# A change to a kernel

A Trainium2 kernel in Tile for eight cores. Each change is traced through the code before it is run; then its result is given, and at the end why.

## The inputs

From the reference program:

~~~python
kernel_name = 'mk_seq_preln_d1_jaxref_r4_62671c'
~~~

The reference program's inputs, by name, type and shape, before any split over the cores:

~~~text
L0_attn_x: bfloat16 [16, 512, 256]
L0_attn_A_log: bfloat16 [256, 16]
L0_attn_D_param: bfloat16 [256]
L0_attn_W_x: bfloat16 [96, 256]
L0_attn_W_dt: bfloat16 [256, 64]
L0_attn_b_dt: bfloat16 [256]
L0_ffn_sim_matrix: bfloat16 [256, 16]
L0_ffn_gates: bfloat16 [16]
L0_ffn_q_proj: bfloat16 [16, 256, 64]
L0_ffn_k_proj: bfloat16 [16, 256, 64]
L0_ffn_v_proj: bfloat16 [16, 256, 64]
L0_ffn_o_proj: bfloat16 [16, 64, 256]
~~~

## The kernel

This version passes the check below. Lines that stand in the diff are not repeated here, as marked.

~~~python
from concourse import mybir
import concourse.bass as bass
F = mybir.ActivationFunctionType
ALU = mybir.AluOpType
AX = mybir.AxisListType
BF = mybir.dt.bfloat16
F16 = mybir.dt.float16
F32 = mybir.dt.float32
U32 = mybir.dt.uint32
EPS = 1e-5
NS, L, D = 2, 512, 256
NT = NS * L // 128
NE, HD = 16, 64
NST = 16
def input_shard_spec():
    return {"L0_attn_x": (("core_a", "core_b", "hbm"), None, None)}
def kernel(tc, ins, outs):
    nc = tc.nc
    v, act, pe, gp = nc.vector, nc.scalar, nc.tensor, nc.gpsimd
    x_in = ins["L0_attn_x"]
    out = outs[0]
# ... lines 22 to 46 stand in the diff
        nc.scalar.dma_start(out=alog[:], in_=ins["L0_attn_A_log"].rearrange("(k p) n -> p k n", p=128))
        dpar = cst.tile([128, 2], BF, name="dpar")
        nc.scalar.dma_start(out=dpar[:], in_=ins["L0_attn_D_param"].rearrange("(k p) -> p k", p=128))
        sim = cst.tile([128, 2, NE], BF, name="sim")
        nc.scalar.dma_start(out=sim[:], in_=ins["L0_ffn_sim_matrix"].rearrange("(k p) e -> p k e", p=128))
# ... lines 52 to 69 stand in the diff
        iota = cst.tile([128, NE], F32, name="iota")
        gp.iota(iota[:], pattern=[[1, NE]], base=0, channel_multiplier=0, allow_small_or_imprecise_dtypes=True)
        nhalf = cst.tile([128, 16], F32, name="nhalf")
# ... lines 73 to 332 stand in the diff
~~~

## The check

Each version is built for the chip and then run in the instruction-level simulator with its race detector on. The run must end, and the outputs must be finite and agree with the reference within bounds. A version can fail by a data race, a semaphore race, a deadlock, NaN or inf, wrong values, a read of memory that it has not written, or a refusal by the build. The simulator fills memory that was never written with NaN and refuses most reads of bytes that still belong to an earlier tile. Tile gives a tile its slot at its first write; tiles of one tag take their slots in the order in which the code first writes them, while other ready work may be reordered; a deadlock over slots is found when the kernel is built.

## Change 1, to the kernel above

~~~diff
--- before.py
+++ after.py
@@ -22,25 +22,29 @@
     from contextlib import ExitStack
     with ExitStack() as ctx:
         cst = ctx.enter_context(tc.sbuf_pool(name="cst", bufs=1))
-        big = ctx.enter_context(tc.sbuf_pool(name="big", bufs=3))
+        shr = ctx.enter_context(tc.sbuf_pool(name="shr", bufs=1))
         big2 = ctx.enter_context(tc.sbuf_pool(name="big2", bufs=2))
         wk = ctx.enter_context(tc.sbuf_pool(name="wk", bufs=2))
         sm = ctx.enter_context(tc.sbuf_pool(name="sm", bufs=4))
         ps_b = ctx.enter_context(tc.psum_pool(name="ps_b", bufs=2))
-        ps_y = ctx.enter_context(tc.psum_pool(name="ps_y", bufs=1))
+        ps_y = ctx.enter_context(tc.psum_pool(name="ps_y", bufs=2))
         ps_p = ctx.enter_context(tc.psum_pool(name="ps_p", bufs=2))
-        ps_m = ctx.enter_context(tc.psum_pool(name="ps_m", bufs=3))
+        ps_m = ctx.enter_context(tc.psum_pool(name="ps_m", bufs=2))
         dram = ctx.enter_context(tc.tile_pool(name="dr", bufs=1, space=bass.MemoryType.DRAM))
         def bank(pool, name, dt=F32):
             n = 512 if dt == F32 else 1024
             return pool.tile([128, n], dt, name=name)
+        H16 = F16
         xs = cst.tile([128, NT, D], BF, name="xs")
-        for s in range(NS):
-            nc.sync.dma_start(out=xs[:, 4 * s:4 * s + 4, :], in_=x_in[s].rearrange("(j p) d -> p j d", p=128))
+        xv = x_in.rearrange("s (j p) d -> p j s d", p=128)
+        xsv = xs[:].rearrange("p (j s) d -> p j s d", s=2)
+        nc.sync.dma_start(out=xsv[:, 0], in_=xv[:, 0])
         wx_s = cst.tile([96, D], BF, name="wx_s")
         nc.scalar.dma_start(out=wx_s[:], in_=ins["L0_attn_W_x"][:, :])
         wdt_s = cst.tile([128, 2, 64], BF, name="wdt_s")
         nc.scalar.dma_start(out=wdt_s[:], in_=ins["L0_attn_W_dt"].rearrange("(k p) r -> p k r", p=128))
+        for j in range(1, 4):
+            nc.sync.dma_start(out=xsv[:, j], in_=xv[:, j])
         wdtT = cst.tile([65, D], BF, name="wdtT")
         nc.scalar.dma_start(out=wdtT[64:65, :], in_=ins["L0_attn_b_dt"][:].unsqueeze(0))
         alog = cst.tile([128, 2, NST], BF, name="alog")
@@ -52,18 +56,22 @@
         gat = cst.tile([128, NE], BF, name="gat")
         nc.scalar.dma_start(out=gat[:], in_=ins["L0_ffn_gates"][:].partition_broadcast(128))
         wall = cst.tile([128, 2, 3072], BF, name="wall")
-        for k in range(2):
-            dst = wall[:, k, 0:2048].rearrange("p (e s d) -> p e s d", e=NE, s=2)
-            nc.sync.dma_start(out=dst[:, :, 0, :], in_=ins["L0_ffn_q_proj"][:, k * 128:(k + 1) * 128, :].rearrange("e c d -> c e d"))
-            nc.sync.dma_start(out=dst[:, :, 1, :], in_=ins["L0_ffn_k_proj"][:, k * 128:(k + 1) * 128, :].rearrange("e c d -> c e d"))
-            dv = wall[:, k, 2048:3072].rearrange("p (e d) -> p e d", e=NE)
-            nc.sync.dma_start(out=dv, in_=ins["L0_ffn_v_proj"][:, k * 128:(k + 1) * 128, :].rearrange("e c d -> c e d"))
         wo = cst.tile([128, 8, D], BF, name="wo")
-        nc.sync.dma_start(out=wo[:], in_=ins["L0_ffn_o_proj"].rearrange("(g two) d c -> (two d) g c", two=2))
-        ones = cst.tile([128, 128], BF, name="ones")
+        def load_big():
+            for k in range(2):
+                dst = wall[:, k, 0:2048].rearrange("p (e s d) -> p e s d", e=NE, s=2)
+                cs = slice(k * 128, (k + 1) * 128)
+                nc.sync.dma_start(out=dst[:, :, 0, :], in_=ins["L0_ffn_q_proj"][:, cs, :].rearrange("e c d -> c e d"))
+                nc.sync.dma_start(out=dst[:, :, 1, :], in_=ins["L0_ffn_k_proj"][:, cs, :].rearrange("e c d -> c e d"))
+                dv = wall[:, k, 2048:3072].rearrange("p (e d) -> p e d", e=NE)
+                nc.sync.dma_start(out=dv, in_=ins["L0_ffn_v_proj"][:, cs, :].rearrange("e c d -> c e d"))
+            nc.sync.dma_start(out=wo[:], in_=ins["L0_ffn_o_proj"].rearrange("(g two) d c -> (two d) g c", two=2))
+        ones = cst.tile([128, 128], H16, name="ones")
         v.memset(ones[:], 1.0)
-        ident = cst.tile([128, 128], BF, name="ident")
+        identb = cst.tile([128, 128], BF, name="identb")
+        ident = cst.tile([128, 128], H16, name="ident")
         gp.affine_select(out=ident[:], in_=ones[:], pattern=[[-1, 128]], compare_op=ALU.is_equal, fill=0.0, base=0, channel_multiplier=1)
+        v.tensor_copy(identb[:], ident[:])
         cmask = cst.tile([128, 128], BF, name="cmask")
         gp.memset(cmask[:], 0.0)
         gp.affine_select(out=cmask[:], in_=cmask[:], pattern=[[-1, 128]], compare_op=ALU.is_ge, fill=-1e30, base=0, channel_multiplier=1)
@@ -73,260 +81,313 @@
         v.memset(nhalf[:], -0.5)
         phalf = cst.tile([128, 16], F32, name="phalf")
         v.memset(phalf[:], 0.5)
+        dlT = cst.tile([65, NS * L], H16, name="dlT")
+        gp.memset(dlT[64:65, :], 1.0)
         wxT = cst.tile([128, 2, 96], BF, name="wxT")
         pt = bank(ps_m, "misc", BF)
         for k in range(2):
-            pe.transpose(pt[:, k * 128:k * 128 + 96], wx_s[:, k * 128:(k + 1) * 128], ident[0:96, 0:96])
-        for k in range(2):
-            act.copy(wxT[:, k, :], pt[:, k * 128:k * 128 + 96])
+            pe.transpose(pt[:, k * 128:k * 128 + 96], wx_s[:, k * 128:(k + 1) * 128], identb[0:96, 0:96])
+        act.copy(wxT[:], pt[:, 0:256].rearrange("p (k c) -> p k c", k=2)[:, :, 0:96])
         pt = bank(ps_m, "misc", BF)
         for k in range(2):
-            pe.transpose(pt[0:64, k * 128:(k + 1) * 128], wdt_s[:, k, :], ident[:])
+            pe.transpose(pt[0:64, k * 128:(k + 1) * 128], wdt_s[:, k, :], identb[:])
         act.copy(wdtT[0:64, :], pt[0:64, 0:256])
-        diagD = cst.tile([128, 2, 128], BF, name="diagD")
-        for k in range(2):
-            v.tensor_scalar(diagD[:, k, :], ident[:], dpar[:, k:k + 1], None, ALU.mult)
         st = cst.tile([128, NT, 6], F32, name="st")
         mv = cst.tile([128, NT, 2], F32, name="mv")
         rs = cst.tile([128, NT], F32, name="rs")
-        xn = cst.tile([128, NT, D], BF, name="xn")
-        xnT = cst.tile([128, 2, NS * L], BF, name="xnT")
-        dlT = cst.tile([65, NS * L], BF, name="dlT")
-        v.memset(dlT[64:65, :], 1.0)
-        bcT = cst.tile([96, NS * L], BF, name="bcT")
+        xn = cst.tile([128, NT, D], H16, name="xn")
+        xnT = cst.tile([128, 2, NS * L], H16, name="xnT")
+        bcT = cst.tile([96, NS * L], H16, name="bcT")
         btd = cst.tile([128, NT, NST], F32, name="btd")
         dtT = cst.tile([128, 2, NS * L], F32, name="dtT")
-        u = cst.tile([128, NT, D], BF, name="u")
-        cbt = []
-        cdr = dram.tile([NST, NS * L], BF, name="cdr")
-        for s in range(NS):
-            sl = slice(4 * s, 4 * s + 4)
-            tl = slice(L * s, L * s + L)
-            for i in range(4 * s, 4 * s + 4):
+        u = cst.tile([128, NT, D], H16, name="u")
+        cdr = dram.tile([NST, NS * L], H16, name="cdr")
+        cbs = {}
+        def load_c(j):
+            cb = big2.tile([128, NST, 256], H16, name="cb")
+            d = nc.sync.dma_start(out=cb[:], in_=cdr[:, j * 256:j * 256 + 256].partition_broadcast(128))
+            cbs[j] = cb
+            return d
+        def prologue(i0, i1):
+            n = i1 - i0
+            for i in range(i0, i1):
                 v.bn_stats(st[:, i, :], xs[:, i, :])
                 v.bn_aggr(mv[:, i, :], st[:, i, :])
-            v.tensor_scalar(rs[:, sl], mv[:, sl, 1], EPS, None, ALU.add)
-            gp.tensor_tensor(rs[:, sl], rs[:, sl], nhalf[:, 0:4], ALU.pow)
-            for i in range(4 * s, 4 * s + 4):
+            v.tensor_scalar(rs[:, i0:i1], mv[:, i0:i1, 1], EPS, None, ALU.add)
+            gp.tensor_tensor(rs[:, i0:i1], rs[:, i0:i1], nhalf[:, 0:n], ALU.pow)
+            for i in range(i0, i1):
                 v.tensor_scalar(xn[:, i, :], xs[:, i, :], mv[:, i, 0:1], rs[:, i:i + 1], ALU.subtract, ALU.mult)
-                pt = bank(ps_m, "misc", BF)
+            for q in range(i0, i1, 2):
+                pt = bank(ps_m, "misc", H16)
+                for i in (q, q + 1):
+                    for k in range(2):
+                        pe.transpose(pt[:, k * 256 + (i - q) * 128:k * 256 + (i - q) * 128 + 128], xn[:, i, k * 128:(k + 1) * 128], ident[:])
+                act.copy(xnT[:, :, q * 128:(q + 2) * 128], pt[:, 0:512].rearrange("p (k t) -> p k t", k=2))
+            pp = bank(ps_p, "pp")
+            tl = slice(i0 * 128, i1 * 128)
+            nt = n * 128
+            for k in range(2):
+                pe.matmul(pp[0:96, 0:nt], wxT[:, k, :], xnT[:, k, tl], start=k == 0, stop=k == 1)
+            act.copy(dlT[0:64, tl], pp[0:64, 0:nt])
+            act.copy(bcT[64:96, tl], pp[64:96, 0:nt])
+            nc.sync.dma_start(out=cdr[:, tl], in_=bcT[80:96, tl])
+            pbt = bank(ps_m, "misc")
+            for i in range(i0, i1):
                 for k in range(2):
-                    pe.transpose(pt[:, k * 128:(k + 1) * 128], xn[:, i, k * 128:(k + 1) * 128], ident[:])
-                act.copy(xnT[:, :, i * 128:(i + 1) * 128], pt[:, 0:256].rearrange("p (k t) -> p k t", k=2))
-            pp = bank(ps_p, "pp")
-            for k in range(2):
-                pe.matmul(pp[0:96, :], wxT[:, k, :], xnT[:, k, tl], start=k == 0, stop=k == 1)
-            act.copy(dlT[0:64, tl], pp[0:64, :])
-            act.copy(bcT[64:96, tl], pp[64:96, :])
-            nc.sync.dma_start(out=cdr[:, tl], in_=bcT[80:96, tl])
-            for hh in range(2):
-                cbt.append((L * s + 256 * hh))
-            pbt = bank(ps_m, "misc")
-            for i in range(4 * s, 4 * s + 4):
+                    pe.matmul(pbt[:, (i - i0) * 16:(i - i0) * 16 + 16], xnT[:, k, i * 128:(i + 1) * 128], wxT[:, k, 64:80], start=k == 0, stop=k == 1)
+            act.copy(btd[:, i0:i1, :], pbt[:, 0:n * 16].rearrange("p (j n) -> p j n", n=16))
+            if n == 2:
+                pd = bank(ps_p, "pp")
                 for k in range(2):
-                    pe.matmul(pbt[:, (i % 4) * 16:(i % 4) * 16 + 16], xnT[:, k, i * 128:(i + 1) * 128], wxT[:, k, 64:80], start=k == 0, stop=k == 1)
-            act.copy(btd[:, sl, :], pbt[:, 0:64].rearrange("p (j n) -> p j n", j=4))
-            for k in range(2):
+                    pe.matmul(pd[:, k * 256:k * 256 + 256], wdtT[:, k * 128:(k + 1) * 128], dlT[:, tl], start=True, stop=True)
+                act.activation(dtT[:, :, tl], pd[:].rearrange("p (k t) -> p k t", k=2), F.Softplus)
+            else:
+                for k in range(2):
+                    pd = bank(ps_p, "pp")
+                    pe.matmul(pd[:, 0:nt], wdtT[:, k * 128:(k + 1) * 128], dlT[:, tl], start=True, stop=True)
+                    act.activation(dtT[:, k, tl], pd[:, 0:nt], F.Softplus)
+            for q in range(i0, i1, 2):
                 pd = bank(ps_p, "pp")
-                pe.matmul(pd[:], wdtT[:, k * 128:(k + 1) * 128], dlT[:, tl], start=True, stop=True)
-                act.activation(dtT[:, k, tl], pd[:], F.Softplus)
-            for i2 in range(2):
-                pd = bank(ps_p, "pp")
-                for q in range(2):
-                    i = 4 * s + 2 * i2 + q
-                    pe.matmul(pd[:, q * 256:(q + 1) * 256], dlT[:, i * 128:(i + 1) * 128], wdtT[:, :], start=True, stop=True)
-                dtt = wk.tile([128, 2, D], BF, name="dtt")
+                for i in (q, q + 1):
+                    pe.matmul(pd[:, (i - q) * 256:(i - q + 1) * 256], dlT[:, i * 128:(i + 1) * 128], wdtT[:, :], start=True, stop=True)
+                dtt = wk.tile([128, 2, D], F32, name="dtt", bufs=1)
                 act.activation(dtt[:], pd[:].rearrange("p (q d) -> p q d", q=2), F.Softplus)
-                i0 = 4 * s + 2 * i2
-                v.tensor_tensor(u[:, i0:i0 + 2, :], dtt[:], xn[:, i0:i0 + 2, :], ALU.mult)
+                v.tensor_tensor(u[:, q:q + 2, :], dtt[:], xn[:, q:q + 2, :], ALU.mult)
+        a_t = {}
+        def exps(i0, i1, k, n0, n1):
+            for n in range(n0, n1):
+                dst, off = a_t[i0]
+                if i0 == 0:
+                    act.activation(dst[:, k, :, n, 1:128], dtT[:, k, 0:256].rearrange("p (i t) -> p i t", i=2)[:, :, 1:128], F.Exp, scale=aneg[:, k, n:n + 1])
+                else:
+                    act.activation(dst[:, k, :, n, 1:128], dtT[:, k, i0 * 128:i1 * 128].rearrange("p (i t) -> p i t", i=i1 - i0)[:, :, 1:128], F.Exp, scale=aneg[:, k, n:n + 1])
+        prologue(0, 2)
         aneg = cst.tile([128, 2, NST], F32, name="aneg")
         act.activation(aneg[:], alog[:], F.Exp)
         v.tensor_scalar(aneg[:], aneg[:], -1.0, None, ALU.mult)
-        sg = cst.tile([128, NE], F32, name="sg")
-        act.activation(sg[:], gat[:], F.Tanh, scale=0.5)
-        v.tensor_scalar(sg[:], sg[:], 0.5, 0.5, ALU.mult, ALU.add)
-        sq32 = cst.tile([128, 2, NE], F32, name="sq32")
-        v.tensor_tensor(sq32[:], sim[:], sim[:], ALU.mult)
-        ones32 = cst.tile([128, 128], F32, name="ones32")
-        v.memset(ones32[:], 1.0)
-        pn = bank(ps_m, "misc")
-        for k in range(2):
-            pe.matmul(pn[:, 0:NE], ones32[:], sq32[:, k, :], start=k == 0, stop=k == 1)
-        rinve = cst.tile([128, NE], F32, name="rinve")
-        v.tensor_copy(rinve[:], pn[:, 0:NE])
-        gp.tensor_tensor(rinve[:], rinve[:], phalf[:], ALU.pow)
-        v.tensor_scalar(rinve[:], rinve[:], 1e-12, None, ALU.max)
-        v.reciprocal(rinve[:], rinve[:])
-        a_t = {}
-        def exps(s, j0, nj):
-            ag = big.tile([128, 2, 2, NST, 128], F16, name="ag")
-            for q in range(nj):
-                a_t[(s, j0 + q)] = ag[:, :, q]
-            t0 = L * s + j0 * 128
-            if j0 == 0:
-                gp.memset(ag[:, :, 0, :, 0:1], 0.0)
-            for k in range(2):
-                for n in range(NST):
-                    o = 0
-                    if j0 == 0:
-                        act.activation(ag[:, k, 0, n, 1:128], dtT[:, k, t0 + 1:t0 + 128], F.Exp, scale=aneg[:, k, n:n + 1])
-                        o = 1
-                    if nj > o:
-                        act.activation(ag[:, k, o:nj, n, :], dtT[:, k, t0 + o * 128:t0 + nj * 128].rearrange("p (j t) -> p j t", j=nj - o), F.Exp, scale=aneg[:, k, n:n + 1])
+        a0 = shr.tile([128, 2, 2, NST, 128], H16, name="a0", tag="shr")
+        a1 = cst.tile([128, 2, 6, NST, 128], H16, name="a1")
+        for i in range(2):
+            a_t[i] = (a0, i)
+        for i in range(2, NT):
+            a_t[i] = (a1, i - 2)
+        for k in range(2):
+            gp.memset(a0[:, k, :, :, 0:1], 0.0)
+            gp.memset(a1[:, k, :, :, 0:1], 0.0)
+        afirst = cst.tile([128, 2, 6, NST], F32, name="afirst")
+        d = load_c(0)
+        with tc.issue_after(d.ins):
+            load_big()
+        exps(0, 2, 0, 0, 16)
+        diagD = cst.tile([128, 2, 128], H16, name="diagD")
+        for k in range(2):
+            v.tensor_scalar(diagD[:, k, :], ident[:], dpar[:, k:k + 1], None, ALU.mult)
         ost = cst.tile([128, NT, D], BF, name="ost")
         qT = cst.tile([64, NS * L], BF, name="qT")
         kT = cst.tile([64, NS * L], BF, name="kT")
         vv = cst.tile([128, NT, HD], BF, name="vv")
-        fixs = {}
-        for s in range(NS):
-            for j in range(4):
-                i = 4 * s + j
-                if i == 0:
-                    exps(0, 0, 1)
-                    exps(0, 1, 1)
-                if i % 2 == 0 and i + 2 < NT:
-                    exps((i + 2) // 4, (i + 2) % 4, 2)
-                if i % 2 == 0:
-                    cb = big2.tile([128, NST, 256], BF, name="cb")
-                    nc.sync.dma_start(out=cb[:], in_=cdr[:, i * 128:i * 128 + 256].partition_broadcast(128))
-                dgb = wk.tile([128, NST, 128], BF, name="dgb")
-                gp.affine_select(out=dgb[:], in_=btd[:, i, :].unsqueeze(2).to_broadcast([128, NST, 128]), pattern=[[0, NST], [-1, 128]], compare_op=ALU.is_equal, fill=0.0, base=0, channel_multiplier=1)
-                yp = bank(ps_y, "yp")
-                pe.matmul(yp[:, 0:D], ident[:], xs[:, i, :], start=True, stop=False)
+        kTv = kT[:].rearrange("p (j s t) -> p j s t", s=2, t=128)
+        fixs, dgbs, yps = {}, {}, {}
+        simN = cst.tile([128, 2, NE], H16, name="simN")
+        sg = cst.tile([128, NE], F32, name="sg")
+        def ffn_consts():
+            act.activation(sg[:], gat[:], F.Tanh, scale=0.5)
+            v.tensor_scalar(sg[:], sg[:], 0.5, 0.5, ALU.mult, ALU.add)
+            sq32 = cst.tile([128, 2, NE], F32, name="sq32")
+            v.tensor_tensor(sq32[:], sim[:], sim[:], ALU.mult)
+            ones32 = cst.tile([128, 128], F32, name="ones32")
+            gp.memset(ones32[:], 1.0)
+            pn = bank(ps_m, "misc")
+            for k in range(2):
+                pe.matmul(pn[:, 0:NE], ones32[:], sq32[:, k, :], start=k == 0, stop=k == 1)
+            rinve = cst.tile([128, NE], F32, name="rinve")
+            v.tensor_copy(rinve[:], pn[:, 0:NE])
+            gp.tensor_tensor(rinve[:], rinve[:], phalf[:], ALU.pow)
+            v.tensor_scalar(rinve[:], rinve[:], 1e-12, None, ALU.max)
+            v.reciprocal(rinve[:], rinve[:])
+            for k in range(2):
+                v.tensor_tensor(simN[:, k, :], sim[:, k, :], rinve[:], ALU.mult)
+        def diag(dst, col):
+            gp.affine_select(out=dst, in_=col.unsqueeze(2).to_broadcast([128, NST, 128]), pattern=[[0, NST], [-1, 128]], compare_op=ALU.is_equal, fill=0.0, base=0, channel_multiplier=1)
+        def scan_k(tiles, k):
+            for i in tiles:
+                if k == 0:
+                    dgb = wk.tile([128, NST, 128], H16, name="dgb")
+                    diag(dgb[:], btd[:, i, :])
+                    dgbs[i] = dgb
+            hs = {i: wk.tile([128, NST, 128], H16, name="h", bufs=5) for i in tiles}
+            for g in range(4):
+                for i in tiles:
+                    ad, off = a_t[i]
+                    av = ad[:, k, off]
+                    fix = fixs.get((i, k))
+                    h = hs[i]
+                    pb = bank(ps_b, "pb")
+                    pe.matmul(pb[:], u[:, i, k * 128:(k + 1) * 128], dgbs[i][:, 4 * g:4 * g + 4, :], start=True, stop=fix is None)
+                    if fix is not None:
+                        pe.matmul(pb[:].rearrange("p (n t) -> p n t", n=4)[:, :, 0], ident[:], fix[:, 4 * g:4 * g + 4], start=False, stop=True)
+                    v.tensor_tensor_scan(h[:, 4 * g:4 * g + 4, :].rearrange("p n t -> p (n t)"), av[:, 4 * g:4 * g + 4, :].rearrange("p n t -> p (n t)"), pb[:], 0.0, ALU.mult, ALU.add)
+            for i in tiles:
+                h = hs[i]
+                if i + 2 < NT:
+                    fix = sm.tile([128, NST], H16, name="fix", bufs=6)
+                    v.tensor_tensor(fix[:].unsqueeze(2), afirst[:, k, i, :].unsqueeze(2), h[:, :, 127:128], ALU.mult)
+                    fixs[(i + 2, k)] = fix
+                if k == 0:
+                    yp = bank(ps_y, "yp")
+                    yps[i] = yp
+                    pe.matmul(yp[:, 0:D], identb[:], xs[:, i, :], start=True, stop=False)
+                    for kk in range(2):
+                        pe.matmul(yp[:, kk * 128:(kk + 1) * 128], xnT[:, kk, i * 128:(i + 1) * 128], diagD[:, kk, :], start=False, stop=False)
+                yp = yps[i]
+                hc = h
+                ct = cbs[i // 2][:, :, (i % 2) * 128:(i % 2) * 128 + 128]
+                for (e, n0, n1) in ((gp, 0, 8), (gp, 8, 16)):
+                    e.tensor_tensor(hc[:, n0:n1, :], h[:, n0:n1, :], ct[:, n0:n1, :], ALU.mult)
+                for n in range(NST):
+                    pe.matmul(yp[:, k * 128:(k + 1) * 128], hc[:, n, :], ident[:], start=False, stop=(k == 1 and n == NST - 1))
+        F_ = {}
+        def ffn_a(i):
+            yp = yps[i]
+            st2 = sm.tile([128, 6], F32, name="st2")
+            mv2 = sm.tile([128, 2], F32, name="mv2")
+            v.bn_stats(st2[:], yp[:, 0:D])
+            v.bn_aggr(mv2[:], st2[:])
+            r2 = sm.tile([128, 1], F32, name="r2")
+            v.tensor_scalar(r2[:], mv2[:, 1:2], EPS, None, ALU.add)
+            gp.tensor_tensor(r2[:], r2[:], nhalf[:, 0:1], ALU.pow)
+            x1 = wk.tile([128, D], BF, name="x1")
+            act.copy(x1[:], yp[:, 0:D])
+            xn2 = wk.tile([128, D], H16, name="xn2")
+            v.tensor_scalar(xn2[:], yp[:, 0:D], mv2[:, 0:1], r2[:], ALU.subtract, ALU.mult)
+            rn = sm.tile([128, 1], F32, name="rn")
+            v.scalar_tensor_tensor(rn[:], mv2[:, 1:2], r2[:], r2[:], ALU.mult, ALU.mult)
+            v.tensor_scalar(rn[:], rn[:], float(D), 1e-24, ALU.mult, ALU.max)
+            gp.tensor_tensor(rn[:], rn[:], nhalf[:, 0:1], ALU.pow)
+            pt = bank(ps_m, "misc", H16)
+            for k in range(2):
+                pe.transpose(pt[:, k * 128:(k + 1) * 128], xn2[:, k * 128:(k + 1) * 128], ident[:])
+            x2T = wk.tile([128, 2, 128], H16, name="x2T")
+            act.copy(x2T[:], pt[:, 0:256].rearrange("p (k t) -> p k t", k=2))
+            pl = bank(ps_m, "misc")
+            for k in range(2):
+                pe.matmul(pl[:, 0:NE], x2T[:, k, :], simN[:, k, :], start=k == 0, stop=k == 1)
+            lg = sm.tile([128, NE], F32, name="lg")
+            v.scalar_tensor_tensor(lg[:], pl[:, 0:NE], rn[:], sg[:], ALU.mult, ALU.subtract)
+            qa = wk.tile([128, 3072], BF, name="qa")
+            for c in range(6):
+                pp = bank(ps_p, "pp")
                 for k in range(2):
-                    pe.matmul(yp[:, k * 128:(k + 1) * 128], xnT[:, k, i * 128:(i + 1) * 128], diagD[:, k, :], start=False, stop=False)
-                for k in range(2):
-                    fix = fixs.get((i, k))
-                    av = a_t[(s, j)][:, k]
-                    if fix is not None:
-                        gp.memset(av[:, :, 0:1], 0.0)
-                    h = wk.tile([128, NST, 128], BF, name="h", bufs=3)
-                    for g in range(4):
-                        pb = bank(ps_b, "pb")
-                        pe.matmul(pb[:], u[:, i, k * 128:(k + 1) * 128], dgb[:, 4 * g:4 * g + 4, :], start=True, stop=j == 0)
-                        if j > 0:
-                            pe.matmul(pb[:].rearrange("p (n t) -> p n t", n=4)[:, :, 0], ident[:], fix[:, 4 * g:4 * g + 4], start=False, stop=True)
-                        v.tensor_tensor_scan(h[:, 4 * g:4 * g + 4, :].rearrange("p n t -> p (n t)"), av[:, 4 * g:4 * g + 4, :].rearrange("p n t -> p (n t)"), pb[:], 0.0, ALU.mult, ALU.add)
-                    if j < 3:
-                        fix = sm.tile([128, NST], BF, name="fix")
-                        v.tensor_tensor(fix[:].unsqueeze(2), a_t[(s, j + 1)][:, k, :, 0:1], h[:, :, 127:128], ALU.mult)
-                        fixs[(i + 1, k)] = fix
-                    hc = wk.tile([128, NST, 128], BF, name="hc", bufs=3)
-                    ct = cb[:, :, (i % 2) * 128:(i % 2) * 128 + 128]
-                    for (e, n0, n1) in ((gp, 0, 4), (gp, 4, 8), (gp, 8, 12), (v, 12, 16)):
-                        e.tensor_tensor(hc[:, n0:n1, :], h[:, n0:n1, :], ct[:, n0:n1, :], ALU.mult)
-                    for n in range(NST):
-                        pe.matmul(yp[:, k * 128:(k + 1) * 128], hc[:, n, :], ident[:], start=False, stop=(k == 1 and n == NST - 1))
-                st2 = sm.tile([128, 6], F32, name="st2")
-                mv2 = sm.tile([128, 2], F32, name="mv2")
-                v.bn_stats(st2[:], yp[:, 0:D])
-                v.bn_aggr(mv2[:], st2[:])
-                r2 = sm.tile([128, 1], F32, name="r2")
-                v.tensor_scalar(r2[:], mv2[:, 1:2], EPS, None, ALU.add)
-                gp.tensor_tensor(r2[:], r2[:], nhalf[:, 0:1], ALU.pow)
-                x1 = wk.tile([128, D], BF, name="x1")
-                act.copy(x1[:], yp[:, 0:D])
-                xn2 = wk.tile([128, D], BF, name="xn2")
-                v.tensor_scalar(xn2[:], yp[:, 0:D], mv2[:, 0:1], r2[:], ALU.subtract, ALU.mult)
-                rn = sm.tile([128, 1], F32, name="rn")
-                v.scalar_tensor_tensor(rn[:], mv2[:, 1:2], r2[:], r2[:], ALU.mult, ALU.mult)
-                v.tensor_scalar(rn[:], rn[:], float(D), None, ALU.mult)
-                gp.tensor_tensor(rn[:], rn[:], phalf[:, 0:1], ALU.pow)
-                v.tensor_scalar(rn[:], rn[:], 1e-12, None, ALU.max)
-                v.reciprocal(rn[:], rn[:])
-                pt = bank(ps_m, "misc", BF)
-                for k in range(2):
-                    pe.transpose(pt[:, k * 128:(k + 1) * 128], xn2[:, k * 128:(k + 1) * 128], ident[:])
-                x2T = wk.tile([128, 2, 128], BF, name="x2T")
-                act.copy(x2T[:], pt[:, 0:256].rearrange("p (k t) -> p k t", k=2))
-                pl = bank(ps_m, "misc")
-                for k in range(2):
-                    pe.matmul(pl[:, 0:NE], x2T[:, k, :], sim[:, k, :], start=k == 0, stop=k == 1)
-                lg = sm.tile([128, NE], F32, name="lg")
-                v.scalar_tensor_tensor(lg[:], pl[:, 0:NE], rn[:], rinve[:], ALU.mult, ALU.mult)
-                v.tensor_tensor(lg[:], lg[:], sg[:], ALU.subtract)
-                m8 = sm.tile([128, 8], F32, name="m8")
-                i8 = sm.tile([128, 8], U32, name="i8")
-                v.max(m8[:], lg[:])
-                v.max_index(i8[:], m8[:], lg[:])
-                idf = sm.tile([128, 2], F32, name="idf")
-                v.tensor_copy(idf[:], i8[:, 0:2])
-                fb = sm.tile([128, NE], F32, name="fb")
-                v.tensor_scalar(fb[:], iota[:], idf[:, 1:2], None, ALU.is_equal)
-                v.scalar_tensor_tensor(fb[:], iota[:], idf[:, 0:1], fb[:], ALU.is_equal, ALU.add)
-                ina = sm.tile([128, 1], F32, name="ina")
-                v.tensor_scalar(ina[:], m8[:, 0:1], 0.0, None, ALU.is_le)
-                acm = sm.tile([128, NE], F32, name="acm")
-                v.tensor_scalar(acm[:], lg[:], 0.0, None, ALU.is_gt)
-                msk = sm.tile([128, NE], F32, name="msk")
-                v.scalar_tensor_tensor(msk[:], fb[:], ina[:], acm[:], ALU.mult, ALU.max)
-                v.tensor_scalar(lg[:], lg[:], 0.0, None, ALU.max)
-                nm = sm.tile([128, 1], F32, name="nm")
-                v.tensor_scalar(nm[:], m8[:, 0:1], -1.0, 0.0, ALU.mult, ALU.min)
-                ew = sm.tile([128, NE], F32, name="ew")
-                act.activation(ew[:], lg[:], F.Exp, bias=nm[:])
-                ws = sm.tile([128, 1], F32, name="ws")
-                rw = sm.tile([128, NE], F32, name="rw")
-                v.scalar_tensor_tensor(rw[:], ew[:], 1.0, msk[:], ALU.mult, ALU.mult, accum_out=ws[:])
-                v.reciprocal(ws[:], ws[:])
-                v.tensor_scalar(rw[:], rw[:], ws[:], None, ALU.mult)
-                dgw = wk.tile([128, NE, 128], BF, name="dgw")
-                gp.affine_select(out=dgw[:], in_=rw[:].unsqueeze(2).to_broadcast([128, NE, 128]), pattern=[[0, NE], [-1, 128]], compare_op=ALU.is_equal, fill=0.0, base=0, channel_multiplier=1)
-                qa = wk.tile([128, 3072], BF, name="qa")
-                for c in range(6):
-                    pp = bank(ps_p, "pp")
-                    for k in range(2):
-                        pe.matmul(pp[:], x2T[:, k, :], wall[:, k, c * 512:(c + 1) * 512], start=k == 0, stop=k == 1)
-                    act.copy(qa[:, c * 512:(c + 1) * 512], pp[:])
-                pq = bank(ps_m, "misc")
-                for e in range(NE):
-                    pe.matmul(pq[:, 0:128], qa[:, e * 128:(e + 1) * 128], dgw[:, e, :], start=e == 0, stop=e == NE - 1)
-                ti = slice(i * 128, (i + 1) * 128)
-                act.mul(qT[:, ti], pq[0:64, 0:128], 0.125)
-                v.tensor_copy(kT[:, ti], pq[64:128, 0:128])
-                pv = bank(ps_m, "misc")
-                for e in range(NE):
-                    pe.matmul(pv[:, 0:HD], dgw[:, e, :], qa[:, 2048 + e * HD:2048 + (e + 1) * HD], start=e == 0, stop=e == NE - 1)
-                act.copy(vv[:, i, :], pv[:, 0:HD])
-                nk = (j + 1) * 128
-                sc = bank(ps_m, "misc")
-                pe.matmul(sc[:, 0:nk], qT[:, ti], kT[:, L * s:L * s + nk], start=True, stop=False)
-                pe.matmul(sc[:, nk - 128:nk], ident[:], cmask[:], start=False, stop=True)
-                mx = sm.tile([128, 1], F32, name="mx")
-                v.tensor_reduce(mx[:], sc[:, 0:nk], AX.X, ALU.max, negate=True)
-                pr = wk.tile([128, L], BF, name="pr")
-                rsum = sm.tile([128, 1], F32, name="rsum")
-                act.activation(pr[:, 0:nk], sc[:, 0:nk], F.Exp, bias=mx[:], accum_out=rsum[:])
-                v.reciprocal(rsum[:], rsum[:])
-                pt = bank(ps_m, "misc", BF)
-                for b in range(j + 1):
-                    pe.transpose(pt[:, b * 128:(b + 1) * 128], pr[:, b * 128:(b + 1) * 128], ident[:])
-                prT = wk.tile([128, L], BF, name="prT")
-                v.tensor_copy(prT[:, 0:nk], pt[:, 0:nk])
-                pa = bank(ps_m, "misc")
-                for b in range(j + 1):
-                    pe.matmul(pa[:, 0:HD], prT[:, b * 128:(b + 1) * 128], vv[:, 4 * s + b, :], start=b == 0, stop=b == j)
-                at = wk.tile([128, HD], BF, name="at")
-                act.mul(at[:], pa[:, 0:HD], rsum[:])
-                mx_t = wk.tile([128, 8, 128], BF, name="mx_t")
-                dgv = dgw[:].rearrange("p (g two) t -> p g two t", two=2)
-                for hf in range(2):
-                    pm = bank(ps_m, "misc")
-                    for two in range(2):
-                        pe.matmul(pm[two * 64:two * 64 + 64, :], at[:], dgv[:, 4 * hf:4 * hf + 4, two, :], start=True, stop=True)
-                    act.copy(mx_t[:, 4 * hf:4 * hf + 4, :], pm[:].rearrange("p (g t) -> p g t", g=4))
-                po = bank(ps_p, "pp")
-                pe.matmul(po[:, 0:D], ident[:], x1[:], start=True, stop=False)
-                for g in range(8):
-                    pe.matmul(po[:, 0:D], mx_t[:, g, :], wo[:, g, :], start=False, stop=g == 7)
-                act.copy(ost[:, i, :], po[:, 0:D])
-                if j % 2 == 0:
-                    continue
-                ev = big2.tile([128, 8, 2, D], BF, name="ev")
-                with tc.collective(replica_groups=[list(range(8))], shared_outs=[ev[:]], sems=1) as cc:
-                    (recv,) = cc.sems
-                    cc.remote_dma_broadcast_einops(ev[:].rearrange("p r j d -> p r (j d)"), ost[:, i - 1:i + 1, :].rearrange("p j d -> p (j d)"), remote_sem=recv, repeat="R p f -> S p R f")
-                    cc.wait_inc(recv, 16, acquire=[ev[:]])
-                ov = out.rearrange("(r s) (j p) d -> s p r j d", s=NS, p=128)
-                for r in range(8):
-                    (nc.sync if r % 2 else nc.scalar).dma_start(out=ov[s][:, r, j - 1:j + 1], in_=ev[:, r])
+                    pe.matmul(pp[:], x2T[:, k, :], wall[:, k, c * 512:(c + 1) * 512], start=k == 0, stop=k == 1)
+                act.copy(qa[:, c * 512:(c + 1) * 512], pp[:])
+            m8 = sm.tile([128, 8], F32, name="m8")
+            i8 = sm.tile([128, 8], U32, name="i8")
+            v.max(m8[:], lg[:])
+            v.max_index(i8[:], m8[:], lg[:])
+            ina = sm.tile([128, 1], U32, name="ina")
+            v.tensor_scalar(ina[:], m8[:, 0:1], 0.0, None, ALU.is_le)
+            nm = sm.tile([128, 1], F32, name="nm")
+            v.tensor_scalar(nm[:], m8[:, 0:1], -1.0, 0.0, ALU.mult, ALU.min)
+            gl = sm.tile([128, NE], F32, name="gl")
+            v.tensor_scalar(gl[:], lg[:], 0.0, None, ALU.max)
+            ew = sm.tile([128, NE], F32, name="ew")
+            act.activation(ew[:], gl[:], F.Exp, bias=nm[:])
+            msk = sm.tile([128, NE], F32, name="msk")
+            v.tensor_scalar(msk[:], iota[:], i8[:, 1:2], ina[:], ALU.is_equal, ALU.mult)
+            v.scalar_tensor_tensor(msk[:], iota[:], i8[:, 0:1], msk[:], ALU.is_equal, ALU.max)
+            v.scalar_tensor_tensor(msk[:], lg[:], 0.0, msk[:], ALU.is_gt, ALU.max)
+            ws = sm.tile([128, 1], F32, name="ws")
+            rw = sm.tile([128, NE], F32, name="rw")
+            v.scalar_tensor_tensor(rw[:], ew[:], 1.0, msk[:], ALU.mult, ALU.mult, accum_out=ws[:])
+            v.reciprocal(ws[:], ws[:])
+            v.tensor_scalar(rw[:], rw[:], ws[:], None, ALU.mult)
+            dgw = wk.tile([128, NE, 128], BF, name="dgw")
+            diag(dgw[:], rw[:])
+            F_[i] = (x1, qa, dgw)
+        def ffn_b(i):
+            j, s = i // 2, i % 2
+            x1, qa, dgw = F_[i]
+            pq = bank(ps_m, "misc")
+            for e in range(NE):
+                pe.matmul(pq[:, 0:128], qa[:, e * 128:(e + 1) * 128], dgw[:, e, :], start=e == 0, stop=e == NE - 1)
+            ti = slice(i * 128, (i + 1) * 128)
+            act.mul(qT[:, ti], pq[0:64, 0:128], 0.125)
+            act.copy(kT[:, ti], pq[64:128, 0:128])
+            pv = bank(ps_m, "misc")
+            for e in range(NE):
+                pe.matmul(pv[:, 0:HD], dgw[:, e, :], qa[:, 2048 + e * HD:2048 + (e + 1) * HD], start=e == 0, stop=e == NE - 1)
+            act.copy(vv[:, i, :], pv[:, 0:HD])
+            nk = (j + 1) * 128
+            sc = bank(ps_m, "misc")
+            pe.matmul(sc[:, 0:nk], qT[:, ti], kTv[:, 0:j + 1, s, :], start=True, stop=False)
+            pe.matmul(sc[:, nk - 128:nk], identb[:], cmask[:], start=False, stop=True)
+            mx = sm.tile([128, 1], F32, name="mx")
+            v.tensor_reduce(mx[:], sc[:, 0:nk], AX.X, ALU.max, negate=True)
+            pr = wk.tile([128, L], BF, name="pr")
+            rsum = sm.tile([128, 1], F32, name="rsum")
+            act.activation(pr[:, 0:nk], sc[:, 0:nk], F.Exp, bias=mx[:], accum_out=rsum[:])
+            v.reciprocal(rsum[:], rsum[:])
+            pt = bank(ps_m, "misc", BF)
+            for b in range(j + 1):
+                pe.transpose(pt[:, b * 128:(b + 1) * 128], pr[:, b * 128:(b + 1) * 128], identb[:])
+            prT = wk.tile([128, L], BF, name="prT")
+            v.tensor_copy(prT[:, 0:nk], pt[:, 0:nk])
+            pa = bank(ps_m, "misc")
+            for b in range(j + 1):
+                pe.matmul(pa[:, 0:HD], prT[:, b * 128:(b + 1) * 128], vv[:, 2 * b + s, :], start=b == 0, stop=b == j)
+            at = wk.tile([128, HD], BF, name="at")
+            act.mul(at[:], pa[:, 0:HD], rsum[:])
+            mx_t = wk.tile([128, 8, 128], BF, name="mx_t")
+            dgv = dgw[:].rearrange("p (g two) t -> p g two t", two=2)
+            for hf in range(2):
+                pm = bank(ps_m, "misc")
+                for two in range(2):
+                    pe.matmul(pm[two * 64:two * 64 + 64, :], at[:], dgv[:, 4 * hf:4 * hf + 4, two, :], start=True, stop=True)
+                act.copy(mx_t[:, 4 * hf:4 * hf + 4, :], pm[:].rearrange("p (g t) -> p g t", g=4))
+            po = bank(ps_p, "pp")
+            pe.matmul(po[:, 0:D], identb[:], x1[:], start=True, stop=False)
+            for g in range(8):
+                pe.matmul(po[:, 0:D], mx_t[:, g, :], wo[:, g, :], start=False, stop=g == 7)
+            act.copy(ost[:, i, :], po[:, 0:D])
+        ov = out.rearrange("(r s) (j p) d -> p j r s d", s=NS, p=128)
+        def gather(i0, i1):
+            n = i1 - i0
+            ev = shr.tile([128, 8, n, D], BF, name="ev", tag="shr")
+            with tc.collective(replica_groups=[list(range(8))], shared_outs=[ev[:]], sems=1) as cc:
+                (recv,) = cc.sems
+                cc.remote_dma_broadcast_einops(ev[:].rearrange("p r j d -> p r (j d)"), ost[:, i0:i1, :].rearrange("p j d -> p (j d)"), remote_sem=recv, repeat="R p f -> S p R f")
+                cc.wait_inc(recv, 16, acquire=[ev[:]])
+            for q in range(n):
+                i = i0 + q
+                nc.sync.dma_start(out=ov[:, i // 2, :, i % 2, :], in_=ev[:, :, q, :])
+        prologue(2, 6)
+        prologue(6, 8)
+        exps(0, 2, 1, 0, 16)
+        for k in range(2):
+            dfirst = dtT[:, k, 256:1024].rearrange("p (i t) -> p i t", t=128)[:, :, 0:1]
+            v.tensor_tensor(afirst[:, k], dfirst.to_broadcast([128, 6, NST]), aneg[:, k, :].unsqueeze(1).to_broadcast([128, 6, NST]), ALU.mult)
+        act.activation(afirst[:], afirst[:], F.Exp)
+        scan_k([0, 1], 0)
+        ffn_consts()
+        scan_k([0, 1], 1)
+        load_c(1)
+        exps(2, 8, 0, 0, 16)
+        scan_k([2], 0)
+        ffn_a(0)
+        exps(2, 8, 1, 0, 16)
+        scan_k([2], 1)
+        ffn_b(0)
+        load_c(2)
+        scan_k([3], 0); ffn_a(1); scan_k([3], 1); ffn_b(1)
+        gather(0, 2)
+        scan_k([4], 0); ffn_a(2); scan_k([4], 1); ffn_b(2)
+        load_c(3)
+        scan_k([5], 0); ffn_a(3); scan_k([5], 1); ffn_b(3)
+        gather(2, 4)
+        ffn_a(4); scan_k([6], 0); ffn_b(4); scan_k([6], 1); ffn_a(5)
+        scan_k([7], 0); ffn_b(5); ffn_a(6)
+        gather(4, 6)
+        scan_k([7], 1); ffn_b(6)
+        gather(6, 7)
+        ffn_a(7); ffn_b(7)
+        gather(7, 8)
~~~

### Trace

1. Hunks in order.
 - Pools: `big` goes; `shr` (1 buffer) comes; `ps_y` goes 1 to 2 and `ps_m` 3 to 2. `xs` is loaded in tile order i = 2j+s.
 - Constants: `wall`/`wo` loads move into `load_big`. `ident` becomes fp16, with `identb` a bf16 copy.
 - Prologue becomes a function over tile ranges; xn, xnT, dlT, bcT, u and cdr become fp16.
 - Decays: `a0` (tag "shr") and `a1` (cst), column 0 zeroed; carry factors in `afirst`.
 - Scan: `scan_k`, with h multiplied by C in place (h bufs=5, no hc), and fix bufs=6.
 - FFN: split into `ffn_a`/`ffn_b`; routing mask and norms rewritten.
 - Output: five `gather` calls with `ev` on tag "shr".
 - A new call order at the end.

2. PSUM: 2+2+2+2 = 8 banks of 2 KiB, all eight. An fp16 `bank` is 1024×2 = 2048 bytes, one bank.

3. SBUF, bytes per partition, padded to 32.
 - cst, inputs and constants: xs 4096, wx_s 512, wdt_s 256, wdtT 512, alog/dpar/sim/gat 192, wall 12288, wo 4096, four 128-wide squares 1024, iota/nhalf/phalf 192. Sum 23168.
 - cst, prologue: dlT 2048, wxT 384, st/mv/rs 288, xn 4096, xnT 4096, bcT 2048, btd 512, dtT 8192, u 4096. Running 48928.
 - cst, rest: aneg 128, a1 49152, afirst 768, diagD 512, ost 4096, qT 2048, kT 2048, vv 1024, simN/sg/sq32/ones32/rinve 832. Running 109536.
 - shr: max(16384, 8192) = 16384. big2: 2×8192 = 16384.
 - wk: dtt 2048, dgb 8192, h 20480, x1/xn2/x2T 3072, qa 12288, dgw 8192, pr/prT 4096, at 256, mx_t 4096. Sum 62720.
 - sm: 672×4 + 192 = 2880.
 - Total 207904. The Trainium skill's SBUF page gives 224 minus 16, about 208 KiB = 212992. It fits with about 5,000 to spare.

4. Tile order. `xsv[:, j]` takes `xv[:, j]`, shaped [p, s, d], so tile 2j+s is block j of sequence s. The carry goes to `fixs[(i + 2, k)]`, the same sequence. Attention uses `kTv[:, 0:j + 1, s, :]` and `vv[:, 2 * b + s, :]`; column j·256+s·128 equals i·128. Output `ov[:, i // 2, :, i % 2, :]` inverts it. For i=5: j=2, s=1. All agree.

5. Prologue (0,2): nt=256, one pd bank holding two start matmuls in separate columns. The second start clears written bits, but neither half accumulates further, so both values survive. (2,6): nt=512, two separate pd banks, with `dtt` filled at q=2 and 4. (6,8) is like the first. dlT row 64 comes from `gp.memset(dlT[64:65, :], 1.0)` and wdtT row 64 from a DMA. All 65 rows are written.

6. Are all decay bytes written? `gp.memset(a0[:, k, :, :, 0:1], 0.0)` and its a1 twin write column 0; exps writes 1:128 for both k, all n, tiles 0–1 from dtT 0:256 and tiles 2–7 from 256:1024. `aneg` is assigned before the first exps call. Every scan read is covered.

7. Carry. `dfirst` is the first dt of tiles 2..7, indices 0..5; afirst = exp(dt·aneg). Tile i uses `afirst[:, k, i, :]`, which is target i+2. With i=0 that is tile 2, with i=5 tile 7. The product with h column 127 is added to column 0 of pb by the ident matmul, where the decay is zero. That equals the recurrence.

8. In-place `hc = h`: is the fix taken after C is multiplied in? The fix's `v.tensor_tensor` reads h earlier in the code, and the GpSimd write comes later, a WAR that Tile tracks. GpSimd touches only SBUF here. Settled.

9. C: `load_c(0)` reads cdr columns 0:256 after prologue(0,2); loads 1–3 come after all prologues. cb has two slots: load 2 needs scans 0,1 done, load 3 needs scan 3 done, both earlier in the code. `issue_after(d.ins)` only queues weights behind load 0, and nothing load 0 needs reads wall or wo.

10. Slot cycle on yp? scan_k([0,1],0) takes both slots. `scan_k([2], 0)` writes yp2 before `ffn_a(0)` is traced, yet yp2 needs yp0 freed. The readers of yp0 are bn_stats, `act.copy(x1[:]...)` and xn2. They need yp0's k=1 matmuls, which precede, and first-use st2, x1 and xn2 slots. None needs yp2. Other ready work may be reordered past the waiting matmuls, and no earlier yp tile is involved, so yp0 is freed. Likewise yp3 waits on ffn_a(1), yp4 on ffn_a(2), yp5 on ffn_a(3), where x1 slots need only ffn_b(i−2). yp6 and yp7 have their release written first.

11. The other slots on that path. h: (0,0),(1,0),(0,1),(1,1),(2,0) are five; (2,1) follows ffn_a(0) and reuses (0,0), whose matmuls are done by then. fix: (2,0),(3,0),(2,1),(3,1),(4,0),(4,1) are six; (5,0) reuses (2,0), read in scan_k([2],0). dgb, qa, dgw and x1 need two at most. misc tiles are each drained before the second next one. No cycle.

12. shr: a0's last readers are scan_k([0,1],1), before gather(0,2). Each later ev waits for the previous one's output DMA. The remote write lands in a slot declared by `shared_outs=[ev[:]]`; the earlier code's four ev tiles over two slots also needed reuse through that mechanism. The n=1 tiles fit the slot. No gather waits on a later compute result.

13. Routing. `i8[:, 1:2]` and `ina[:]` are both U32; the Trainium skill's DVE scalar page requires two pointer scalars to share a dtype and lists 32-bit integers as readable, so this is legal. Mask: top-1 always set, top-2 only if the maximum is ≤ 0, and positives set. When the maximum is positive, top-1 is positive anyway, so it equals the old mask. rn is max(D·var·r2², 1e-24)^-0.5, the old reciprocal with the same floor. simN folds in rinve.

14. Dtypes. Transposes match: xn, xn2 with fp16 ident and pt; wx_s, wdt_s, pr with identb and bf16 pt. Some matmuls mix bf16 with fp16 (wxT with xnT, x2T with wall). The Trainium skill does not say whether that pairing is refused; both are 16-bit and neither is fp32. fp16 has the finer mantissa, and the normalised values sit well inside its range, so error should shrink.

15. Weighing: no printed line gives a certain fault. The riskiest new access is the yp2 write ahead of ffn_a(0), closed by yp0's readers depending on nothing from tile 2. Residual doubt lies in the mixed 16-bit matmuls and the narrow SBUF margin. The forecast is a pass.

Verdict before the run: it passes the check (chance of passing: 80 in 100).

### Result

The version passed the check.

## Why change 1 passed

A near version read memory that it had not written, or went out of bounds:

~~~text
concourse.bass_interp.WorkerFailure: Worker process crashed during simulation: 1 (exit code 1), 2 (exit code 1), 3 (exit code 1), 4 (exit code 1), 5 (exit code 1), 6 (exit code 1), 7 (exit code 1), 8 (exit code 1)
Worker 1 raised RuntimeError: Attempt to read data for sbuf tensor diagD_250 (id: 39) accessed memory that's uninitialized
(The other workers' errors are in this exception's `raised`, and on stderr.)
~~~

From that version to this one (the hunks that bear on the fault; 4 others are left out):

~~~diff
--- before.py
+++ after.py
@@ -179,4 +181,6 @@
         exps(0, 2, 0, 0, 16)
         diagD = cst.tile([128, 2, 128], H16, name="diagD")
+        for k in range(2):
+            v.tensor_scalar(diagD[:, k, :], ident[:], dpar[:, k:k + 1], None, ALU.mult)
         ost = cst.tile([128, NT, D], BF, name="ost")
         qT = cst.tile([64, NS * L], BF, name="qT")
@@ -188,6 +192,4 @@
         sg = cst.tile([128, NE], F32, name="sg")
         def ffn_consts():
-            for k in range(2):
-                v.tensor_scalar(diagD[:, k, :], ident[:], dpar[:, k:k + 1], None, ALU.mult)
             act.activation(sg[:], gat[:], F.Tanh, scale=0.5)
             v.tensor_scalar(sg[:], sg[:], 0.5, 0.5, ALU.mult, ALU.add)
@@ -363,8 +361,12 @@
                 i = i0 + q
                 nc.sync.dma_start(out=ov[:, i // 2, :, i % 2, :], in_=ev[:, :, q, :])
-        scan_k([0, 1], 0)
         prologue(2, 6)
         prologue(6, 8)
         exps(0, 2, 1, 0, 16)
+        for k in range(2):
+            dfirst = dtT[:, k, 256:1024].rearrange("p (i t) -> p i t", t=128)[:, :, 0:1]
+            v.tensor_tensor(afirst[:, k], dfirst.to_broadcast([128, 6, NST]), aneg[:, k, :].unsqueeze(1).to_broadcast([128, 6, NST]), ALU.mult)
+        act.activation(afirst[:], afirst[:], F.Exp)
+        scan_k([0, 1], 0)
         ffn_consts()
         scan_k([0, 1], 1)
~~~

The place most easily broken is the first read of `diagD`. `scan_k` at k == 0 multiplies `diagD[:, kk, :]` into `yp`. The first such call is `scan_k([0, 1], 0)`, which comes before `ffn_consts()`.

This version fills both halves straight after `diagD = cst.tile([128, 2, 128], H16, name="diagD")`, with `v.tensor_scalar(diagD[:, k, :], ident[:], dpar[:, k:k + 1], None, ALU.mult)`. Every scan call comes later in the code, so Tile orders the matmuls behind that write.

The near version filled `diagD` only inside `ffn_consts()`, and called that after `scan_k([0, 1], 0)`. Its matmuls read bytes with no earlier write in program order, so there was no write for Tile to order them behind. The message names `diagD_250` as uninitialized; the reader is likely that matmul, since no other printed line reads the tile. The rule comes from the message and the check: a matmul's read, like this one of `diagD`, needs an earlier write.

In the kernel before the change, the same multiply stood ahead of the scan loop, which protected it. The near diff also adds the lines that fill `afirst`, the carry factors, and moves `scan_k([0, 1], 0)` behind the later prologues; the run shows nothing about those lines, because it stopped at `diagD`. On a chip the near version would use whatever SBUF held there (not run).

The trace in hindsight. The forecast was right, but the place the near version broke was never examined: no step asks who writes `diagD` before `scan_k([0, 1], 0)`. Step 5 made that test for `dlT` and `wdtT`, and step 6 for the decays, but none made it for `diagD`.

Step 10 decided the slot question soundly. The pass settles its doubt, and in this check the mixed 16-bit matmuls and space margin of steps 14 and 15.

Two steps are thin. Step 12's "four ev tiles over two slots" is right, since `ev` and `cb` were separate tags in `big2`, each with two slots. Its "Each later ev waits for the previous one's output DMA" covers one core only; for the peers' buffers the trace leaned on `shared_outs`, whose working is not printed. Step 11's "misc tiles are each drained before the second next one" was asserted, not traced, but it holds: the readers of each `misc` tile stand in the code before the next one is written.

To carry over. When a change moves a constant's fill into a helper or moves a helper's call, list each tile the helper writes and check that its first reader comes after the call in the code.
